# A change to a kernel

A Trainium2 kernel in raw Bass. Each change is traced through the code before it is run; then its result is given, and at the end why.

## The inputs

From the reference program:

~~~python
kernel_name = 'mk_hybrid_d1_jaxref_r4_9d0803'
~~~

The reference program's inputs, by name, type and shape:

~~~text
L0_attn_a_x: float32 [2, 2048, 256]
L0_attn_a_Wq: float32 [256, 256]
L0_attn_a_bq: float32 [256]
L0_attn_a_Wk: float32 [256, 64]
L0_attn_a_bk: float32 [64]
L0_attn_a_Wv: float32 [256, 64]
L0_attn_a_bv: float32 [64]
L0_attn_a_Wo: float32 [256, 256]
L0_attn_a_bo: float32 [256]
L0_attn_b_Wq: float32 [256, 256]
L0_attn_b_Wk: float32 [256, 256]
L0_attn_b_Wv: float32 [256, 256]
L0_attn_b_Wo: float32 [256, 256]
L0_attn_b_Wg1: float32 [256, 16]
L0_attn_b_Wg2: float32 [16, 256]
L0_attn_b_ln_w: float32 [256]
L0_attn_b_ln_b: float32 [256]
L0_ffn_cn_w1: float32 [256, 256]
L0_ffn_cn_b1: float32 [256]
L0_ffn_cn_w2: float32 [256, 128]
L0_ffn_cn_b2: float32 [128]
L0_ffn_cn_w3: float32 [128, 64]
L0_ffn_cn_b3: float32 [64]
L0_ffn_cn_w4: float32 [64, 1]
L0_ffn_cn_b4: float32 [1]
L0_ffn_gc_w1: float32 [256, 128]
L0_ffn_gc_b1: float32 [128]
L0_ffn_gc_w2: float32 [128, 64]
L0_ffn_gc_b2: float32 [64]
L0_ffn_gc_w3: float32 [64, 1]
L0_ffn_gc_b3: float32 [1]
L0_ffn_adaptive_range: float32 [1]
~~~

## The kernel

This version passes the check below. Parts that the changes do not touch are left out, as marked.

~~~python
from contextlib import ExitStack
import numpy as np
import concourse.bass as bass
from concourse import mybir
F32 = mybir.dt.float32
BF16 = mybir.dt.bfloat16
ACT = mybir.ActivationFunctionType
ALU = mybir.AluOpType
AX_X = mybir.AxisListType.X
P = 128
BATCH, SEQ, DIM = 2, 2048, 256
TOKENS = BATCH * SEQ
KT = DIM // P
CH = 512
NCH = TOKENS // CH
# ... lines 16 to 19 left out
CPG = SEQ // CH
# ... lines 21 to 24 left out
QT = CH // P
KC = SEQ // CH
MAXU = GROUP * QT * KC
REDUCED = MAXU + 1
SWAPS = (MAXU // 2, MAXU // 2 + 2)
EARLY = (STEPS - KV_HEADS) * GROUP
HALF = P // 2
JP = GROUP // 2
COARSE = 4 * HD
FINE = 2 * HD
FINE_M = FINE + 2
# ... lines 36 to 40 left out
CYCLES = 3
FN = CYCLES * NCH
AHEAD = 16
# ... lines 44 to 51 stand in the diff
def hybrid_block(nc, x, wq, bq, wk, bk, wv, bv, wo, bo, lq, lk, lv, lo, g1, g2, ln_w, ln_b,
                 c1, d1, c2, d2, c3, d3, c4, d4, e1, f1, e2, f2, e3, f3, ar,
                 ident_in, cos_in, sin_in, causal_in, head_in, diag_in, sign_in, out):
    with ExitStack() as ctx:
        def sb(name, shape, dt=F32):
            return ctx.enter_context(nc.sbuf_tensor(name, shape, dt))
        def sem(name):
# ... lines 59 to 64 stand in the diff
        X = sb("X", [P, TILES, DIM])
        YT = sb("YT", [P, KT, TOKENS])
        ident = sb("ident", [P, P])
# ... lines 68 to 72 left out
        c1_s = sb("c1_s", [P, KT, DIM])
        c2_s = sb("c2_s", [P, KT, P])
        c3_s = sb("c3_s", [P, 64])
        c4_s = sb("c4_s", [P, P])
        e1_s = sb("e1_s", [P, KT, P])
        e2_s = sb("e2_s", [P, 64])
        e3_s = sb("e3_s", [64, P])
        last_c = sb("last_c", [P, 2])
# ... lines 81 to 86 left out
        g2_s = sb("g2_s", [HD, DIM])
        cos_s = sb("cos_s", [P, TPB, HD // 2])
# ... lines 89 to 95 stand in the diff
        half_b = sb("half_b", [P, 2])
        coup = sb("coup", [P, 4])
# ... lines 98 to 126 left out
        for at_, v in ((D1, d1), (LW, ln_w), (LB, ln_b)):
            for kt in range(KT):
                weights.append((bias[:, at_ + kt:at_ + kt + 1], col(v[kt * P:(kt + 1) * P])))
        xn = sb("xn", [P, 2, 4, DIM])
# ... lines 131 to 141 stand in the diff
        o_sb = sb("o_sb", [P, 2, CH])
        mx = sb("mx", [P, 2, MAXU])
# ... lines 144 to 151 left out
        cb = sb("cb", [P, BATCH])
        WORK = 13 * 1024
        work = sb("work", [P, WORK])
        at = [0]
        def take(*shape, dt=F32):
            n = int(np.prod(shape))
            words = n if dt == F32 else n // 2
            ap = work[:, at[0]:at[0] + words]
            at[0] += words
            assert at[0] <= WORK, at[0]
            if dt != F32:
                ap = ap.bitcast(dt)
            names = "abcd"[:len(shape)]
            return ap.rearrange(f"p ({' '.join(names)}) -> p {' '.join(names)}", **dict(zip(names, shape)))
# ... lines 166 to 172 stand in the diff
        def part(c, pt):
            return (part_a if c < CPG else part_b)[:, c % 2, pt]
# ... lines 175 to 179 left out
        ka, qa = take(2, SEQ, dt=BF16), take(2, JP, CH, dt=BF16)
        def prob(u):
            return YT[:, u % 8 // CPG, u % CPG * CH:(u % CPG + 1) * CH]
# ... lines 183 to 190 stand in the diff
        rt = take(4, 2 * HEADS, HD // 2)
        gate, v_x = take(2, DIM), take(2, HEADS, 32)
        k_t, q_t = take(2, KT, P), take(2, KT, P)
# ... lines 194 to 198 left out
        on_t = take(2, KT, P)
        stats = sb("stats", [P, 6])
        mv = sb("mv", [P, 2, 2])
# ... lines 202 to 231 stand in the diff
            return s // (CPG * KV_HEADS) * KV_HEADS + s % KV_HEADS
        bank_of, after_of = [], []
        oldest, used = [0, 1, 2], {b: b - 4 for b in range(3)}
        for x_ in range(MAXU):
            b_ = oldest[1 if x_ in SWAPS else 0]
            oldest = [o for o in oldest if o != b_] + [b_]
            bank_of.append(b_)
            after_of.append(used[b_] + 1)
            used[b_] = x_
        assert oldest == [0, 1, 2]
# ... lines 242 to 248 stand in the diff
            return 3 if c < FREE else 6
        def buffer_of(c):
            return c // CPG * 2 + c % 2
        def stored(eng, pt, c):
            if c >= 0:
                eng.wait_ge(p_st[pt][buffer_of(c)], STORED * (c % CPG // 2 + 1))
                eng.wait_ge(k_st[pt][buffer_of(c)], 16 * (c % CPG // 2 + 1))
        def tiles(c):
            return slice(4 * c, 4 * c + 4)
# ... lines 258 to 261 left out
        def through_tiles(eng, visit):
# ... lines 263 to 269 left out
            with eng.Fori(0, (TPB - 4) // 2) as i:
                visit(2 * i + TPB + 2, 0, 2 * i + 4)
# ... lines 272 to 277 stand in the diff
        block = ctx.enter_context(nc.Block())
        @block.sync
        def _(sp):
            xr = x.rearrange("b (c t p) f -> (b c) p t f", t=4, p=P)
            yr = out.rearrange("b (c t p) f -> (b c) p t f", t=4, p=P)
            sp.dma_start(ident[:], ident_in).then_inc(id_ld, 16)
            for c in range(NCH):
                sp.dma_start(X[:, tiles(c), :], xr[c]).then_inc(x_ld[c], 16)
                if c == 1:
                    for dst, src in first_weights:
                        sp.dma_start(dst, src).then_inc(w0_ld, 16)
# ... lines 289 to 316 left out
            def load_negated(p):
                for g in range(2):
                    for b in range(QT):
                        row, of = g * HALF + FINE, 32 * b + g * NEG // 2
# ... lines 321 to 416 left out
            sp.wait_ge(den_inv, 2)
# ... lines 418 to 428 stand in the diff
            def turn_rows(st, c, kt):
                g = st * NCH + c
                if st == 0:
                    wait(pe, n_y, 2 * c + kt if c > FREE else 2 * (c - 2) + kt + 1)
                elif st == 2:
                    pe.wait_ge(n_y, 2 * (g - 2) + kt + 1)
                elif c >= 1:
                    pe.wait_ge(n_y, 2 * (g - 1) + kt + 1)
# ... lines 437 to 440 left out
            def turn_chunk(st, c):
                pe.wait_ge(n_xn, st * NCH + c + 1)
                for kt in range(KT):
                    turn_rows(st, c, kt)
# ... lines 445 to 456 left out
            def project_values(c, *those):
                wait(pe, p_val, c)
                for t in those:
                    for kt in range(KT):
                        tok = c * CH + t * P
# ... lines 462 to 476 left out
            def max_mm(i, p, x):
# ... lines 478 to 482 left out
                rows = slice(g * HALF, g * HALF + COARSE)
# ... lines 484 to 508 left out
            def step(i, p, ahead, before=True):
# ... lines 510 to 517 left out
                def scores(t, jp):
# ... lines 519 to 526 left out
                    for g in range(2):
                        rows = slice(g * HALF, g * HALF + FINE_M)
# ... lines 529 to 595 left out
            def feed_forward(k):
                base, pairs = k * FN, k * FN // 2
                def global_net(layer, b):
                    done = 6 * k + 3 * b + layer
                    wait(pe, f_ga, done)
                    if layer == 0:
                        pe.wait_ge(f_sum, 2 * k + b + 1)
                        for kt in range(KT):
                            m = mm(ps[:, 7, 0:1], e1_s[:, kt, :], gm[:, kt, b:b + 1], start=kt == 0, stop=kt == KT - 1)
                    if layer == 1:
                        m = mm(ps[0:64, 7, 0:1], e2_s[:], gh1[:, b:b + 1], start=True, stop=True)
# ... lines 607 to 623 stand in the diff
                        pe.wait_ge(f_a1, base + n)
# ... lines 625 to 691 stand in the diff
                wait(pe, l_r, n - 2)
                for kt in range(KT):
                    m = mm(ps[:, 0, :], y_st8[:, p, kt, :], lqk_s[:, kt, :], start=kt == 0, stop=kt == KT - 1)
                m.then_inc(l_qk, 1)
# ... lines 696 to 708 left out
            def energy(n, p):
# ... lines 710 to 713 left out
                for kt in range(KT):
                    for i in range(4):
                        rows = slice(32 * i, 32 * i + 32)
# ... lines 717 to 740 left out
            def rows(n):
# ... lines 742 to 762 left out
            def pipeline(n, p, place):
# ... lines 764 to 780 left out
                if is_tile(n - 1):
# ... lines 782 to 788 stand in the diff
            through_tiles(pe, pipeline)
# ... lines 790 to 795 left out
        def _(act):
            fn = act.activation
            def put_row(st, c, kt):
                act.wait_ge(n_t, 2 * (st * NCH + c) + kt + 1)
                act.copy(YT[:, kt, ch(c)], ps[:, turn_bank(st, c, kt), :]).then_inc(n_y, 1)
            def put_rows(st, c):
                for kt in range(KT):
                    put_row(st, c, kt)
# ... lines 804 to 845 left out
            def step(i, p, before=True):
                s = 2 * i + p
                for t in range(KTILES):
                    for j in range(GROUP):
# ... lines 850 to 853 left out
                        fn(prob(u), ps[:, S_BANK + u % S_RING, :], ACT.Exp, scale=HD ** -0.5).then_inc(exp_ok, 1)
# ... lines 855 to 862 left out
                step(i, 1)
# ... lines 864 to 870 stand in the diff
                m.then_inc(n_xn, 1)
            def feed_forward(k):
                base, pairs = k * FN, k * FN // 2
                def global_net(layer, b):
                    act.wait_ge(f_g, 6 * k + 3 * b + layer + 1)
                    if layer == 0:
                        fn(gh1[:, b:b + 1], ps[:, 7, 0:1], ACT.Gelu, bias=bias[:, F1:F1 + 1], scale=1.0 / SEQ).then_inc(f_ga, 1)
                    if layer == 1:
# ... lines 879 to 920 stand in the diff
                    for b in range(BATCH):
                        if n == GLOBAL_AT[b] + 2:
# ... lines 923 to 944 stand in the diff
                fn(qk_a[:, p, :], ps[:, 0, :], ACT.Silu).then_inc(l_silu, 1)
            def values_gate(n, p):
# ... lines 947 to 953 left out
                fn(gate[:, p, :], ps[:, 1, DIM:2 * DIM], ACT.Tanh, scale=0.5).then_inc(l_gate, 1)
# ... lines 955 to 963 left out
            def affine(n, p):
                act.wait_ge(l_y, n + 1)
                wait(act, l_w, n - 1)
                for kt in range(KT):
                    m = fn(on_t[:, p, kt, :], ps[:, 7, kt * P:(kt + 1) * P], ACT.Identity,
                           bias=bias[:, LB + kt:LB + kt + 1], scale=bias[:, LW + kt:LW + kt + 1])
# ... lines 970 to 998 left out
        def _(dve):
# ... lines 1000 to 1005 stand in the diff
                wait(dve, n_mv, g - 1)
                for t in range(4):
                    m = dve.bn_stats(bn6[:, c % 2, t], X[:, 4 * c + t, :])
# ... lines 1009 to 1016 stand in the diff
            def scaled(st, c):
                g = st * NCH + c
                dve.wait_ge(n_rs, g + 1)
                wait(dve, n_t, 2 * (g - 1))
# ... lines 1021 to 1023 left out
                m.then_inc(n_xn, 1)
            def chunk_sum(k, v):
                dve.wait_ge(n_y, 2 * ((2 * k + 1) * NCH + v + 1))
                dve.tensor_reduce(gmc[:, :, v:v + 1], YT[:, :, ch(v)], AX_X, ALU.add).then_inc(f_csum, 1)
            def batch_sum(k, b):
                dve.wait_ge(f_csum, k * NCH + CPG * (b + 1))
                dve.tensor_reduce(gm[:, :, b:b + 1], gmc[:, :, CPG * b:CPG * (b + 1)], AX_X, ALU.add).then_inc(f_sum, 1)
# ... lines 1031 to 1058 left out
            dve.wait_ge(w0_ld, 16 * len(first_weights))
            for c in range(FREE):
                scaled(0, c + 2)
                if c + 3 < NCH:
                    dve.wait_ge(x_ld[c + 3], 16)
                    moments_of(0, c + 3)
                residue(c)
# ... lines 1066 to 1081 stand in the diff
            def negated_high(s, last=False):
                dve.wait_ge(a_max, REDUCED * (s + 1) + (0 if last else 1))
                wait(dve, nm_t, s)
                dve.tensor_scalar(negq[:].rearrange("p (g r a) -> p g r a", g=2, r=2)[:, :, 0, :],
                                  mxq[:].rearrange("p (g a) -> p g a", g=2), -1.0, None, ALU.mult).then_inc(nm_hi, 1)
            def negated_low(s):
                dve.wait_ge(nm_hi, s + 1)
                parts = negq[:].rearrange("p (g r a) -> p g r a", g=2, r=2)
                dve.scalar_tensor_tensor(out=parts[:, :, 1, :], in0=mxq[:].rearrange("p (g a) -> p g a", g=2), scalar=-1.0,
                                         in1=parts[:, :, 0, :], op0=ALU.mult, op1=ALU.subtract).then_inc(nm_low, 1)
# ... lines 1092 to 1095 left out
            def maxima(s, p, before=True):
                for x in range(MAXU):
                    at_ = (x % 2 * JP * QT + x // 2 // KC) * KC + x // 2 % KC
# ... lines 1099 to 1127 left out
            def add_attention(c):
                dve.wait_ge(o_mm, c + 1)
                for h in range(2):
                    own = slice(4 * c + 2 * h, 4 * c + 2 * h + 2)
# ... lines 1132 to 1161 left out
            scaled(1, 6)
            chunk_sum(0, 4)
# ... lines 1164 to 1212 stand in the diff
                return v[:, :, 0, :], v[:, :, 1, :]
# ... lines 1214 to 1306 left out
        def _(pool):
            def root(st, c):
                g = st * NCH + c
# ... lines 1310 to 1323 stand in the diff
                pool.tensor_tensor(X[:, tiles(c), :], X[:, tiles(c), :],
                                   bo_s[:].rearrange("p (a n) -> p a n", a=1).broadcast_to((P, 4, DIM)), ALU.add).then_inc(n_bo, 1)
            def residue(c):
                pool.wait_ge(p_act, 3 * (c + 1))
                pool.tensor_tensor(qkf(c), qkf(c), part(c, 0), ALU.subtract).then_inc(p_res, 1)
            def low(c):
# ... lines 1330 to 1336 stand in the diff
            for pt in range(3):
                for c in (CPG - 2, CPG - 1):
                    stored(pool, pt, c)
            pool.wait_ge(p_low, CPG)
# ... lines 1341 to 1353 left out
            pool.wait_ge(w_ld, 16 * len(weights))
# ... lines 1355 to 1358 left out
            pool.wait_ge(n_bo, NCH)
            with pool.Fori(1, STEPS // 2) as i:
                values(2 * i, 0)
# ... lines 1362 to 1367 stand in the diff
                wait(pool, l_vg, n - 1)
                pool.tensor_copy(y_st8[:, p], YT[:, :, bass.ds(n * P, P)]).then_inc(l_ys, 1)
# ... lines 1370 to 1386 left out
            for n in range(TILES - 4, TILES):
# ... lines 1388 to 1390 left out
                for c in {TILES - 3: (0,), TILES - 2: (1,)}.get(n, ()):
# ... lines 1392 to 1397 stand in the diff
        'L0_ffn_cn_w1', 'L0_ffn_cn_b1', 'L0_ffn_cn_w2', 'L0_ffn_cn_b2', 'L0_ffn_cn_w3', 'L0_ffn_cn_b3',
# ... lines 1399 to 1432 left out
~~~

## The check

Each version is built for the chip and then run in the instruction-level simulator with its race detector on. The run must end, and the outputs must be finite and agree with the reference within bounds. A version can fail by a data race, a semaphore race, a deadlock, NaN or inf, wrong values, a read of memory that it has not written, or a refusal by the build. The simulator fills memory that was never written with NaN and refuses most reads of bytes that still belong to an earlier tile.

## Change 1, to the kernel above

~~~diff
--- before.py
+++ after.py
@@ -44,8 +44,9 @@
 NEG = 2 * GROUP * QT
 S_BANK, S_RING = 3, 4
 GLOBAL_AT = (5, 9)
-Y_LAG = 6
 LAG = 3
+U_LAG, N_LAG, R_LAG = 6, 7, 8
+ORDER = tuple((y, c) for y in range(CYCLES) for c in range(NCH))
 TILES = TOKENS // P
 TPB = SEQ // P
 HPK = P // HD
@@ -59,6 +60,7 @@
             return ctx.enter_context(nc.semaphore(name))
         q_scr = nc.dram_tensor("q_scr", [STEPS, GROUP, 3, HD, CH], BF16, kind="Internal").ap()
         k_scr = nc.dram_tensor("k_scr", [NKV, 3, HD, SEQ], BF16, kind="Internal").ap()
+        z_scr = nc.dram_tensor("z_scr", [2, CYCLES - 1, TOKENS], F32, kind="Internal").ap()
         o_scr = nc.dram_tensor("o_scr", [STEPS, GROUP, 32, CH], F32, kind="Internal").ap()
         inv_scr = nc.dram_tensor("inv_scr", [STEPS * GROUP, CH], F32, kind="Internal").ap()
         ps = ctx.enter_context(nc.psum_tensor("ps", [P, 8, CH], F32))
@@ -89,7 +91,8 @@
         sin_s = sb("sin_s", [P, TPB, HD // 2])
         causal = sb("causal", [P, P])
         head = sb("head", [P, HPK])
-        minus = sb("minus", [P, P])
+        ct_s = sb("ct_s", [P, KT, DIM])
+        w4_s = sb("w4_s", [P, 2])
         diag = sb("diag", [P, HEADS, HD])
         bias = sb("bias", [P, 20])
         BQ, BK, BO, D1, D2, D3, D4, F1, F2, F3, AR, LW, LB, SG = 0, 2, 3, 5, 7, 8, 9, 10, 11, 12, 13, 14, 16, 18
@@ -131,11 +134,24 @@
         bn6 = sb("bn6", [P, 2, 4, 6])
         moments = sb("moments", [P, NCH, 4, 2])
         var4 = sb("var4", [P, NCH, 4])
-        root4 = sb("root4", [P, NCH, 4])
-        shift4 = sb("shift4", [P, NCH, 4])
+        norm4 = sb("norm4", [P, NCH, 2, 4])
+        root4, shift4 = norm4[:, :, 0, :], norm4[:, :, 1, :]
         eps4 = sb("eps4", [P, 4])
         mhalf4 = sb("mhalf4", [P, 4])
         minus4 = sb("minus4", [P, 4])
+        one4 = sb("one4", [P, 2, 4])
+        z_tok = sb("z_tok", [P, 2, NCH, 4])
+        z_end = sb("z_end", [P, NCH, 4])
+        c_tok = sb("c_tok", [P, 2, 2, 4])
+        prod4 = sb("prod4", [P, 2, 4])
+        ab4 = sb("ab4", [P, 2, 2, 4])
+        own4 = sb("own4", [P, NCH, 2, 4])
+        own1 = sb("own1", [P, NCH, 2, 4])
+        turn4 = sb("turn4", [P, NCH, 2, 4])
+        c_end = sb("c_end", [P, 2, 4])
+        mix4 = sb("mix4", [P, 2, 2, 2, 4])
+        v4 = sb("v4", [P, NCH, 2, 4])
+        u4 = sb("u4", [P, NCH, 2, 4])
         vals = sb("vals", [P, NKV, KTILES, 32])
         den = sb("den", [P, CH])
         den_last = sb("den_last", [P, (P - EARLY) * CH // P])
@@ -166,7 +182,8 @@
         qkf_a = take(2, 3, CH)
         part_a = take(2, 3, 3, CH, dt=BF16)
         projections_end = at[0]
-        qkf_b = [take(3, CH), sb("qkf_b", [P, 3, CH])[:]]
+        qkf_last = sb("qkf_b", [P, 3, CH])
+        qkf_b = [take(3, CH), qkf_last[:]]
         part_b = sb("part_b", [P, 2, 3, 3, CH], BF16)
         def qkf(c):
             return qkf_a[:, c % 2] if c < CPG else qkf_b[c % 2]
@@ -183,8 +200,15 @@
         at[0] = WORK - 2 * SEQ
         a_in, a_inv = take(2, KT, CH), take(2, KT, CH)
         at[0] = 0
-        h1, h2, h3 = take(2, KT, CH), take(4, CH), take(2, CH)
-        th, cs, tw = take(NCH, CH), take(4, CH), take(2, KT, CH)
+        th, h1, h2, h3 = take(NCH, CH), take(2, KT, CH), take(4, CH), take(2, CH)
+        cs, tw = take(4, CH), take(2, KT, CH)
+        first = [vals[:].rearrange("p a b d -> p (a b d)"),
+                 part_b[:].rearrange("p a b c n -> p (a b c n)")[:, 0:2 * CPG * KT * CH].bitcast(F32)]
+        first = [f.rearrange("p (c k n) -> p c k n", c=CPG, k=KT) for f in first]
+        turned_x = [o_sb[:].rearrange("p a n -> p (a n)"), qkf_last[:, 0:2].rearrange("p a n -> p (a n)")]
+        turned_x = [u.rearrange("p (t q n) -> p t q n", t=4, q=4) for u in turned_x]
+        def summed(c):
+            return first[c // CPG][:, c % CPG]
         at[0] = 0
         y_st8 = take(2, KT, P)
         qk_a, qk_r = take(2, 2 * DIM), take(2, 2 * DIM)
@@ -202,30 +226,29 @@
         var_e = sb("var_e", [P, 2])
         rstd = sb("rstd", [P, 2])
         parity = sb("parity", [P, 2])
-        def turned_by(c):
-            return th[:, 2 * (c - 4):2 * (c - 4) + 2, :] if c in (4, 5) else tw[:, c % 2]
         def v_heads(p, kt):
             pairs = v_x[:, p, kt * HPK:(kt + 1) * HPK].rearrange("p (i a) d -> p i (a d)", a=2)
             return bass.AP(pairs.tensor, pairs.offset, [pairs.ap[0], pairs.ap[1], [32 + HD, 2], [1, HD]])
-        names = """id_ld w0_ld w_ld consts cols c_dve c_neg n_bn n_mv n_ve n_rs n_sm n_sh n_xn n_t n_y n_bo
+        names = """id_ld w0_ld w_ld consts cols c_dve c_tw n_bn n_mv n_ve n_rs n_sm n_sh n_xn n_t n_y n_bo
             p_mm p_act p_res p_mid p_low p_val v_ones kb_ones a_mm a_max
             nm_hi nm_low nm_t m_ld qk_mm exp_ok pv_mm o_ev v_st den_ld den_inv inv_st o_norm o_mm
-            o_res w_gt w_ge w_gm w_gs f_csum f_sum f_g f_ga f_cb f_h1 f_a1 f_h2 f_a2 f_h3 f_a3 f_z f_th f_cs f_tw f_up f_out
+            o_res w_gt w_ge w_gm w_gs f_csum f_sum f_g f_ga f_cb f_h1 f_a1 f_h2 f_a2 f_h3 f_a3 f_z f_th f_cs f_tw f_up f_out f_as f_d z_st f_pre f_pa f_co f_ze f_c3 f_cm f_mx f_u f_v
             l_par l_vz l_ys l_qk l_vg l_silu l_v l_gate l_rt l_rope l_t l_kt l_qt l_qx l_e l_em
             l_o l_s l_sx l_oe l_ot l_r l_bn l_mv l_ve l_rs l_n l_y l_ye l_w l_x
-            y_tr y_st """.split()
+            y_st """.split()
         S = {n: sem(n) for n in names}
-        (id_ld, w0_ld, w_ld, consts, cols, c_dve, c_neg, n_bn, n_mv, n_ve, n_rs, n_sm, n_sh, n_xn, n_t, n_y, n_bo,
+        (id_ld, w0_ld, w_ld, consts, cols, c_dve, c_tw, n_bn, n_mv, n_ve, n_rs, n_sm, n_sh, n_xn, n_t, n_y, n_bo,
          p_mm, p_act, p_res, p_mid, p_low, p_val, v_ones, kb_ones, a_mm, a_max,
          nm_hi, nm_low, nm_t, m_ld, qk_mm, exp_ok, pv_mm, o_ev, v_st, den_ld, den_inv, inv_st, o_norm, o_mm,
-         o_res, w_gt, w_ge, w_gm, w_gs, f_csum, f_sum, f_g, f_ga, f_cb, f_h1, f_a1, f_h2, f_a2, f_h3, f_a3, f_z, f_th, f_cs, f_tw, f_up, f_out,
+         o_res, w_gt, w_ge, w_gm, w_gs, f_csum, f_sum, f_g, f_ga, f_cb, f_h1, f_a1, f_h2, f_a2, f_h3, f_a3, f_z, f_th, f_cs, f_tw, f_up, f_out, f_as, f_d, z_st, f_pre, f_pa, f_co, f_ze, f_c3, f_cm, f_mx, f_u, f_v,
          l_par, l_vz, l_ys, l_qk, l_vg, l_silu, l_v, l_gate, l_rt, l_rope, l_t, l_kt, l_qt, l_qx, l_e, l_em,
          l_o, l_s, l_sx, l_oe, l_ot, l_r, l_bn, l_mv, l_ve, l_rs, l_n, l_y, l_ye, l_w, l_x,
-         y_tr, y_st, ) = [S[n] for n in names]
+         y_st, ) = [S[n] for n in names]
         qa_ld, qb_ld, o_st, o_ld = (
             [sem(f"{n}{p}") for p in range(2)] for n in ("qa_ld", "qb_ld", "o_st", "o_ld"))
         p_st, k_st = ([[sem(f"{n}{pt}{p}") for p in range(4)] for pt in range(3)] for n in ("p_st", "k_st"))
         x_ld = [sem(f"x_ld{c}") for c in range(NCH)]
+        zt_ld = [sem(f"zt_ld{q}") for q in range(NCH // 2)]
         def ch(c):
             return slice(c * CH, (c + 1) * CH)
         def kv_of(s):
@@ -242,7 +265,7 @@
         def turn_bank(st, c, kt):
             if st == 0 and c > FREE:
                 return 7
-            return (4 + 2 * (c % 2) + kt, 5 + kt, 1 + 2 * (c % 2) + kt, 5 + kt)[st]
+            return (4 + 2 * (c % 2) + kt, 5 + kt, (5 + kt, 1 + 6 * kt)[c % 2], 5 + kt)[st]
         def qk_bank(c, n):
             return n if c < FREE else 3 + n
         def value_bank(c):
@@ -272,6 +295,16 @@
                 visit(2 * i + TPB + 3, 1, 2 * i + 5)
             for n in range(TILES - 2, TILES + 2):
                 visit(n, n % 2, 0)
+        def firsts(n):
+            return sum(y < CYCLES - 1 for y, _ in ORDER[:n])
+        def updates(n):
+            return sum(y > 0 for y, _ in ORDER[:n])
+        def middles(n):
+            return sum(0 < y < CYCLES - 1 for y, _ in ORDER[:n])
+        def b_bank(c):
+            return 5 * (c % 2)
+        def at_end(n):
+            return 0 <= n < FN and ORDER[n][0] == CYCLES - 1
         def wait(eng, s, value):
             if not isinstance(value, int) or value > 0:
                 eng.wait_ge(s, value)
@@ -418,11 +451,25 @@
             sp.dma_start(inv_scr[EARLY:P].rearrange("r (a n) -> (r a) n", a=P // (P - EARLY)), den_last[:]).then_inc(inv_st, 16)
             sp.wait_ge(inv_st, 32)
             load_inverses(NCH - 1)
+            def by_token(k, y, q):
+                j = (k * (CYCLES - 1) + y) * NCH // 2 + q
+                own = slice(2 * q, 2 * q + 2)
+                tokens = z_scr[k, y, 2 * q * CH:(2 * q + 2) * CH]
+                sp.wait_ge(f_th, 2 * (j + 1))
+                sp.dma_start(tokens.rearrange("(a c n) -> a c n", a=1, c=2), th[0:1, own, :]).then_inc(z_st, 16)
+                sp.wait_ge(z_st, 16 * (j + 1))
+                wait(sp, f_pre, k * NCH // 2)
+                wait(sp, zt_ld[q], 16 * (2 * k + y))
+                sp.dma_start(z_tok[:, y, own, :].rearrange("p c t -> p (c t)"),
+                             tokens.rearrange("(x p) -> p x", p=P), allow_slow_non_contiguous=True).then_inc(zt_ld[q], 16)
+            for k in range(2):
+                for y in range(CYCLES - 1):
+                    for q in range(NCH // 2):
+                        by_token(k, y, q)
             for c in range(NCH):
-                for h in range(2):
-                    sp.wait_ge(f_out, 2 * (NCH + c) + h + 1)
-                    sp.dma_start(yr[c][:, 2 * h:2 * h + 2], X[:, 4 * c + 2 * h:4 * c + 2 * h + 2, :]).then_inc(y_st, 16)
-            sp.wait_ge(y_st, 16 * 2 * NCH)
+                sp.wait_ge(f_out, NCH + c + 1)
+                sp.dma_start(yr[c], X[:, tiles(c), :]).then_inc(y_st, 16)
+            sp.wait_ge(y_st, 16 * NCH)
         @block.tensor
         def _(pe):
             mm = pe.matmul
@@ -607,17 +654,21 @@
                     if layer == 2:
                         m = mm(ps[:, 7, 0:1], e3_s[:], gh2[0:64, b:b + 1], start=True, stop=True)
                     m.then_inc(f_g, 1)
-                def layers(n, pair, c, has):
-                    if has(0):
-                        if has(-NCH):
-                            pe.wait_ge(f_up, base + n - NCH + 1)
+                def layers(n, pair, has):
+                    if has(0) and ORDER[n][0] < CYCLES - 1:
+                        y, c = ORDER[n]
+                        if y == 0:
+                            pe.wait_ge(n_y, 2 * ((2 * k + 1) * NCH + c + 1))
+                            wait(pe, f_as, k * NCH + c)
+                            w, b_ = c1_s, 0
                         else:
-                            pe.wait_ge(n_y, 2 * ((2 * k + 1) * NCH + n + 1))
-                        if has(-1):
-                            pe.wait_ge(f_a1, base + n)
+                            pe.wait_ge(f_as, (k + 1) * NCH)
+                            pe.wait_ge(c_tw, 2)
+                            wait(pe, f_d, k * NCH + c - 1)
+                            w, b_ = ct_s, b_bank(c)
                         for mt in range(KT):
                             for kt in range(KT):
-                                m = mm(ps[:, mt, :], c1_s[:, kt, mt * P:(mt + 1) * P], YT[:, kt, ch(c)],
+                                m = mm(ps[:, b_ + mt, :], w[:, kt, mt * P:(mt + 1) * P], YT[:, kt, ch(c)],
                                        start=kt == 0, stop=kt == KT - 1)
                         m.then_inc(f_h1, 1)
                     if has(-1):
@@ -625,67 +676,52 @@
                         if has(-2):
                             pe.wait_ge(f_a2, base + n - 1)
                         for kt in range(KT):
-                            m = mm(ps[:, 2, :], c2_s[:, kt, :], h1[:, (c - 1) % 2, kt, :], start=kt == 0, stop=kt == KT - 1)
+                            m = mm(ps[:, 2, :], c2_s[:, kt, :], h1[:, (n - 1) % 2, kt, :], start=kt == 0, stop=kt == KT - 1)
                         m.then_inc(f_h2, 1)
-                    if c % 2 == 1 and has(-3) and has(-2):
+                    if n % 2 == 1 and has(-3) and has(-2):
                         pe.wait_ge(f_a2, base + n - 1)
                         if has(-5):
-                            pe.wait_ge(f_th, base + n - 3)
+                            wait(pe, f_th, k * 2 * NCH + firsts(n - 3))
+                            wait(pe, f_ze, k * NCH // 2 + (n - 3 - firsts(n - 3)) // 2)
                         for o in range(2):
-                            m = mm(ps[64 * o:64 * o + 64, 3, :], c3_s[:], h2[:, (c - 3 + o) % 4, :], start=True, stop=True)
+                            m = mm(ps[64 * o:64 * o + 64, 3, :], c3_s[:], h2[:, (n - 3 + o) % 4, :], start=True, stop=True)
                         m.then_inc(f_h3, 1)
-                    if c % 2 == 0 and has(-4) and has(-3):
+                    if n % 2 == 0 and has(-4) and has(-3):
                         pe.wait_ge(f_a3, pairs + pair - 1)
-                        for o in range(2):
-                            rows = slice(64 * o, 64 * o + 64)
-                            m = mm(ps[:, 4 - o, :], c4_s[rows, :], h3[rows, (c // 2) % 2, :], start=True, stop=True)
+                        slot = (n // 2) % 2
+                        if at_end(n - 4):
+                            pe.wait_ge(cols, 3)
+                            for t in range(4):
+                                m = mm(ps[:, 4, 2 * t:2 * t + 2], h3[:, slot, t * P:(t + 1) * P], w4_s[:], start=True, stop=True)
+                        else:
+                            for o in range(2):
+                                rows = slice(64 * o, 64 * o + 64)
+                                m = mm(ps[:, 4 - o, :], c4_s[rows, :], h3[rows, slot, :], start=True, stop=True)
                         m.then_inc(f_z, 1)
                 st = 2 * k + 1
                 if k == 0:
                     turn_chunk(st, 0)
                     turn_chunk(st, 1)
                     pe.wait_ge(o_res, NCH - 1)
-                for n in range(FN + LAG):
+                for n in range(FN + R_LAG + 1):
                     for b in range(BATCH):
                         if 0 <= n - GLOBAL_AT[b] < 3:
                             global_net(n - GLOBAL_AT[b], b)
-                    layers(n, n // 2, n % NCH, lambda d: 0 <= n + d < FN)
+                    layers(n, n // 2, lambda d: 0 <= n + d < FN)
                     if k == 0 and n == 3:
                         out_projection(NCH - 1)
                     if n + 2 < NCH:
                         if k == 0 and n + 2 == 5:
                             pe.wait_ge(o_res, NCH)
                         turn_chunk(st, n + 2)
-                    back = n - (FN - NCH + Y_LAG)
-                    if 0 <= back < 2:
-                        rejoin(k, back)
-                pe.wait_ge(f_th, base + FN)
-                pe.wait_ge(c_neg, 1)
-                for c in range(2, NCH):
-                    rejoin(k, c)
-                    if k == 0 and c >= 3:
-                        turn_chunk(2, c - 3)
-                if k == 0:
-                    turn_chunk(2, NCH - 3)
-                    project_qk(0, 0)
-                    turn_chunk(2, NCH - 2)
-                    project_qk(1, 1)
-                    turn_chunk(2, NCH - 1)
-            def rejoin(k, c):
-                pe.wait_ge(f_up, (k + 1) * FN - NCH + c + 1)
-                for h in range(2):
-                    if c >= 1:
-                        pe.wait_ge(f_out, 2 * (k * NCH + c - 1) + h + 1)
-                    for t in (2 * h, 2 * h + 1):
-                        for kt in range(KT):
-                            tok = c * CH + t * P
-                            to = ps[:, 5 + h, (t % 2) * DIM + kt * P:(t % 2) * DIM + (kt + 1) * P]
-                            if c < 2:
-                                m = pe.transpose(to, YT[:, kt, tok:tok + P], ident[:])
-                            else:
-                                mm(to, YT[:, kt, tok:tok + P], ident[:], start=True, stop=False)
-                                m = mm(to, turned_by(c)[:, kt, t * P:(t + 1) * P], (ident, minus)[kt][:], start=False, stop=True)
-                    m.then_inc(y_tr, 1)
+                    if k == 0 and at_end(n - R_LAG):
+                        c = ORDER[n - R_LAG][1]
+                        if c == 0:
+                            pe.wait_ge(f_d, NCH)
+                            pe.wait_ge(f_ga, 6)
+                        if c >= NCH - 2:
+                            project_qk(c - (NCH - 2), c - (NCH - 2))
+                        turn_chunk(2, c)
             def project_qk(n, p):
                 pe.wait_ge(l_ys, n + 1)
                 wait(pe, l_silu, n)
@@ -782,7 +818,7 @@
                     norm_turn(n - 1, 1 - p)
             feed_forward(0)
             pe.wait_ge(f_ga, 6)
-            pe.wait_ge(f_out, 2 * NCH)
+            pe.wait_ge(f_ze, NCH // 2)
             pe.wait_ge(n_y, 2 * 3 * NCH)
             turn(0, 0)
             project_vg(0, 0)
@@ -864,7 +900,7 @@
             collect(STEPS - 1, STEPS // 2 - 1, 1)
             def spread(st, c):
                 g = st * NCH + c
-                act.wait_ge(n_sh, g - 2 * NCH + 1)
+                act.wait_ge(n_sh, g - NCH + 1)
                 act.wait_ge(n_t, 2 * (g - 1))
                 for t in range(4):
                     m = fn(xn[:, c % 2, t], X[:, 4 * c + t, :], ACT.Identity, bias=shift4[:, c, t:t + 1], scale=root4[:, c, t:t + 1])
@@ -879,42 +915,62 @@
                         fn(gh2[0:64, b:b + 1], ps[0:64, 7, 0:1], ACT.Gelu, bias=bias[0:64, F2:F2 + 1]).then_inc(f_ga, 1)
                     if layer == 2:
                         fn(gth[:, b:b + 1], ps[:, 7, 0:1], ACT.Tanh, bias=half_b[:, 1:2], scale=0.5).then_inc(f_ga, 1)
-                def layers(n, pair, c, has):
+                def layers(n, pair, has):
                     if has(0):
-                        act.wait_ge(f_h1, base + n + 1)
+                        y, c = ORDER[n]
+                        if y == 0:
+                            act.wait_ge(f_h1, k * 2 * NCH + firsts(n + 1))
+                        else:
+                            act.wait_ge(f_up, k * 2 * NCH + updates(n + 1))
                         if has(-2):
                             act.wait_ge(f_h2, base + n - 1)
                         for mt in range(KT):
-                            m = fn(h1[:, c % 2, mt, :], ps[:, mt, :], ACT.Gelu, bias=bias[:, D1 + mt:D1 + mt + 1])
+                            m = fn(h1[:, n % 2, mt, :], ps[:, mt, :] if y == 0 else summed(c)[:, mt, :], ACT.Gelu,
+                                   bias=bias[:, D1 + mt:D1 + mt + 1])
                         m.then_inc(f_a1, 1)
+                        if y == 0:
+                            act.copy(summed(c), ps[:, 0:KT, :]).then_inc(f_as, 1)
                     if has(-1):
                         act.wait_ge(f_h2, base + n)
                         if has(-5):
-                            act.wait_ge(f_h3, pairs + pair - 1 - (c + 1) % 2)
-                        fn(h2[:, (c - 1) % 4, :], ps[:, 2, :], ACT.Gelu, bias=bias[:, D2:D2 + 1]).then_inc(f_a2, 1)
-                    if c % 2 == 1 and has(-3) and has(-2):
+                            act.wait_ge(f_h3, pairs + pair - 1 - (n + 1) % 2)
+                        fn(h2[:, (n - 1) % 4, :], ps[:, 2, :], ACT.Gelu, bias=bias[:, D2:D2 + 1]).then_inc(f_a2, 1)
+                    if n % 2 == 1 and has(-3) and has(-2):
                         act.wait_ge(f_h3, pairs + pair)
                         if has(-7):
                             act.wait_ge(f_z, pairs + pair - 2)
-                        fn(h3[:, (c // 2 - 1) % 2, :], ps[:, 3, :], ACT.Gelu, bias=bias[:, D3:D3 + 1]).then_inc(f_a3, 1)
-                    if c % 2 == 0 and has(-4) and has(-3):
+                        fn(h3[:, (n // 2 - 1) % 2, :], ps[:, 3, :], ACT.Gelu, bias=bias[:, D3:D3 + 1]).then_inc(f_a3, 1)
+                    if n % 2 == 0 and has(-4) and has(-3):
                         act.wait_ge(f_z, pairs + pair - 1)
-                        for o in range(2):
-                            fn(th[:, (c - 4 + o) % NCH, :], ps[:, 4 - o, :], ACT.Tanh, bias=half_b[:, 0:1], scale=0.5).then_inc(f_th, 1)
+                        c = ORDER[n - 4][1]
+                        if at_end(n - 4):
+                            fn(z_end[:, c:c + 2, :], ps[:, 4, 0:8].rearrange("p (t o) -> p o t", o=2), ACT.Tanh,
+                               bias=half_b[:, 0:1], scale=0.5).then_inc(f_ze, 1)
+                        else:
+                            wait(act, z_st, 16 * (k * NCH + firsts(n - 3) // 2 - NCH // 2))
+                            for o in range(2):
+                                fn(th[:, c + o, :], ps[:, 4 - o, :], ACT.Tanh, bias=half_b[:, 0:1], scale=0.5).then_inc(f_th, 1)
                 def coupled(*those):
                     for n in those:
-                        c, b = n % NCH, n % NCH // CPG
-                        act.wait_ge(f_th, base + n + 1)
+                        c, b = ORDER[n][1], ORDER[n][1] // CPG
+                        act.wait_ge(f_th, k * 2 * NCH + firsts(n + 1))
                         act.wait_ge(f_cb, 2 * k + b + 1)
-                        wait(act, f_up, base + n - 3)
+                        wait(act, f_up, k * 2 * NCH + firsts(n + 1) - 4)
                         fn(cs[:, c % 4, :], th[:, c, :], ACT.Identity, bias=cb[:, b:b + 1], scale=coup[:, 1:2]).then_inc(f_cs, 1)
+                def turned_rows(c):
+                    act.wait_ge(f_mx, k * NCH // 2 + c // 2 + 1)
+                    wait(act, f_out, k * NCH + c - 1)
+                    for t in range(4):
+                        m = fn(turned_x[c % 2][:, t], X[:, 4 * c + t, :].rearrange("p (q n) -> p q n", q=4), ACT.Identity,
+                               bias=u4[:, c, 1, t:t + 1], scale=u4[:, c, 0, t:t + 1])
+                    m.then_inc(f_u, 1)
                 st = 2 * k + 1
                 if k == 0:
                     put_rows(st, 0)
                     put_rows(st, 1)
                     act.wait_ge(w_ld, 16 * len(weights))
-                    act.wait_ge(c_dve, 3)
-                for n in range(FN + LAG):
+                    act.wait_ge(c_dve, 2)
+                for n in range(FN + R_LAG + 1):
                     for b in range(BATCH):
                         if 0 <= n - GLOBAL_AT[b] < 3:
                             global_net(n - GLOBAL_AT[b], b)
@@ -923,22 +979,23 @@
                             coupled(CPG * b, CPG * b + 1)
                     if k == 1 and n + 2 < NCH:
                         spread(st, n + 2)
-                    layers(n, n // 2, n % NCH, lambda d: 0 <= n + d < FN)
+                    layers(n, n // 2, lambda d: 0 <= n + d < FN)
                     for b in range(BATCH):
                         if n == GLOBAL_AT[b] + 2:
                             coupled(CPG * b + 2, CPG * b + 3)
-                    if n % 2 == 0 and n - 4 >= NCH:
+                    if n % 2 == 0 and n >= 4 and ORDER[min(n - 4, FN - 1)][0] == 1:
                         coupled(n - 4, n - 3)
                     if n + 2 < NCH:
                         put_rows(st, n + 2)
-                if k == 0:
-                    for c in range(NCH + 1):
-                        if c < NCH:
-                            spread(2, c)
-                        if c >= 1:
-                            put_rows(2, c - 1)
-                        if c >= NCH - 2 and c < NCH:
+                    if at_end(n - U_LAG):
+                        turned_rows(ORDER[n - U_LAG][1])
+                    if k == 0 and at_end(n - N_LAG):
+                        spread(2, ORDER[n - N_LAG][1])
+                    if k == 0 and at_end(n - R_LAG):
+                        c = ORDER[n - R_LAG][1]
+                        if c >= NCH - 2:
                             queries_keys(c - (NCH - 2), c - (NCH - 2))
+                        put_rows(2, c)
             def queries_keys(n, p):
                 act.wait_ge(l_qk, n + 1)
                 wait(act, l_rope, n - 1)
@@ -1000,6 +1057,10 @@
             dve.memset(eps4[:], EPS).then_inc(consts, 1)
             dve.memset(mhalf4[:], -0.5).then_inc(consts, 1)
             dve.memset(minus4[:], -1.0).then_inc(consts, 1)
+            dve.memset(one4[:, 0, :], 1.0)
+            dve.memset(one4[:, 1, :], 0.0)
+            dve.memset(w4_s[0:64, 1:2], 0.0)
+            dve.memset(w4_s[64:P, 0:1], 0.0).then_inc(consts, 1)
             dve.memset(vals[:, :, :, HD:32], 1.0).then_inc(v_ones, 1)
             def moments_of(st, c):
                 g = st * NCH + c
@@ -1009,8 +1070,8 @@
                 m.then_inc(n_bn, 1)
                 dve.wait_ge(n_bn, g + 1)
                 wait(dve, n_rs, g - NCH + 1)
-                if st == 3:
-                    dve.wait_ge(n_sh, c + 1)
+                if st >= 2:
+                    dve.wait_ge(n_sh, g - 2 * NCH + 1)
                 for t in range(4):
                     m = dve.bn_aggr(moments[:, c, t], bn6[:, c % 2, t])
                 m.then_inc(n_mv, 1)
@@ -1066,16 +1127,17 @@
                 put_values(c)
                 low(c)
             dve.wait_ge(w_ld, 16 * len(weights))
-            dve.tensor_scalar(minus[:], ident[:], -1.0, None, ALU.mult).then_inc(c_neg, 1)
+            dve.tensor_scalar(ct_s[:, 0, :], c1_s[:, 1, :], bias[:, SG:SG + 1], -1.0, ALU.mult, ALU.mult).then_inc(c_tw, 1)
+            dve.tensor_scalar(ct_s[:, 1, :], c1_s[:, 0, :], bias[:, SG:SG + 1], None, ALU.mult).then_inc(c_tw, 1)
+            dve.tensor_copy(w4_s[0:64, 0:1], last_c[0:64, 0:1])
+            dve.tensor_copy(w4_s[64:P, 1:2], last_c[64:P, 0:1])
             dve.tensor_copy(c4_s[:], last_c[:, 0:1].broadcast_to((P, P))).then_inc(cols, 1)
-            dve.tensor_copy(e3_s[:], last_c[0:64, 1:2].broadcast_to((64, P))).then_inc(cols, 1)
+            dve.tensor_copy(e3_s[:], last_c[0:64, 1:2].broadcast_to((64, P))).then_inc(cols, 2)
             dve.tensor_scalar(half_b[:, 0:1], bias[:, D4:D4 + 1], 0.5, None, ALU.mult)
             dve.tensor_scalar(half_b[:, 1:2], bias[:, F3:F3 + 1], 0.5, None, ALU.mult).then_inc(c_dve, 1)
-            dve.tensor_tensor(coup[:, 0:1], bias[:, AR:AR + 1], bias[:, SG:SG + 1], ALU.mult).then_inc(c_dve, 1)
-            dve.wait_ge(c_dve, 2)
-            dve.tensor_scalar(coup[:, 1:2], coup[:, 0:1], 0.3, None, ALU.mult)
-            dve.tensor_scalar(coup[:, 2:3], bias[:, SG:SG + 1], 0.1, None, ALU.mult)
-            dve.tensor_scalar(coup[:, 3:4], coup[:, 0:1], 0.7, None, ALU.mult).then_inc(c_dve, 1)
+            dve.memset(coup[:, 2:3], 0.1)
+            dve.tensor_scalar(coup[:, 1:2], bias[:, AR:AR + 1], 0.3, None, ALU.mult)
+            dve.tensor_scalar(coup[:, 3:4], bias[:, AR:AR + 1], 0.7, None, ALU.mult).then_inc(c_dve, 1)
             def row_maxima(s, p):
                 dve.wait_ge(a_max, REDUCED * (s + 1) - 1)
                 dve.tensor_reduce(mxq[:], mx[:, p].rearrange("p (a b) -> p a b", b=KC), AX_X, ALU.max).then_inc(a_max, 1)
@@ -1164,49 +1226,65 @@
             scaled(1, 7)
             def feed_forward(k):
                 base = k * FN
-                def update(n, c):
-                    p = c % 2
-                    dve.wait_ge(f_cs, base + n + 1)
-                    to = tw[:, p]
-                    if n >= FN - NCH + 2:
-                        to = turned_by(c)
-                        if c < 4:
-                            dve.wait_ge(f_up, base + n - 1)
-                        if c >= 6:
-                            dve.wait_ge(y_tr, 2 * (k * NCH + c - 4) + 2)
-                        dve.tensor_tensor(to[:, 0, :], cs[:, c % 4, :], YT[:, 1, ch(c)], ALU.mult).then_inc(f_tw, 1)
-                        dve.tensor_tensor(to[:, 1, :], cs[:, c % 4, :], YT[:, 0, ch(c)], ALU.mult).then_inc(f_up, 1)
-                        return
-                    dve.tensor_tensor(to[:, 0, :], cs[:, c % 4, :], YT[:, 1, ch(c)], ALU.mult)
-                    dve.tensor_tensor(to[:, 1, :], cs[:, c % 4, :], YT[:, 0, ch(c)], ALU.mult).then_inc(f_tw, 1)
-                    dve.wait_ge(f_tw, base + n + 1)
-                    dve.tensor_tensor(YT[:, 0, ch(c)], YT[:, 0, ch(c)], tw[:, p, 0, :], ALU.add)
-                    dve.tensor_tensor(YT[:, 1, ch(c)], YT[:, 1, ch(c)], tw[:, p, 1, :], ALU.subtract).then_inc(f_up, 1)
+                def update(n):
+                    y, c = ORDER[n]
+                    p, done = n % 2, k * 2 * NCH + updates(n + 1)
+                    before = ORDER.index((y - 1, c))
+                    by = cs[:, c % 4, :].rearrange("p (a n) -> p a n", a=1).broadcast_to((P, KT, CH))
+                    own, at_ = YT[:, :, ch(c)], b_bank(c)
+                    dve.wait_ge(f_cs, k * 2 * NCH + firsts(before + 1))
+                    if y == 1:
+                        dve.wait_ge(f_h1, k * 2 * NCH + firsts(n + 1))
+                        dve.tensor_tensor(own, by, summed(c), ALU.mult)
+                        dve.tensor_tensor(tw[:, p], ps[:, at_:at_ + KT, :], by, ALU.mult).then_inc(f_tw, 1)
+                    else:
+                        dve.tensor_tensor(tw[:, p], own, by, ALU.mult).then_inc(f_tw, 1)
+                    dve.wait_ge(f_tw, done)
+                    dve.tensor_tensor(summed(c), summed(c), tw[:, p], ALU.add).then_inc(f_up, 1)
+                    if y == 1:
+                        dve.tensor_tensor(own, ps[:, at_:at_ + KT, :], own, ALU.subtract).then_inc(f_d, 1)
+                def last_coupling(q):
+                    b, own, done = q // 2, slice(2 * q, 2 * q + 2), k * NCH // 2 + q + 1
+                    by = c_end[:].rearrange("p c (a t) -> p c a t", a=1).broadcast_to((P, 2, 2, 4))
+                    dve.wait_ge(f_ze, done)
+                    dve.tensor_scalar(c_end[:], z_end[:, own, :], coup[:, 1:2], cb[:, b:b + 1], ALU.mult, ALU.add).then_inc(f_c3, 1)
+                    dve.wait_ge(f_c3, done)
+                    dve.wait_ge(f_pre, done)
+                    dve.tensor_tensor(mix4[:, 0], own4[:, own], by, ALU.mult)
+                    dve.tensor_tensor(mix4[:, 1], turn4[:, own], by, ALU.mult).then_inc(f_cm, 1)
+                    dve.wait_ge(f_cm, done)
+                    dve.tensor_tensor(v4[:, own], own1[:, own], mix4[:, 1], ALU.subtract)
+                    dve.tensor_tensor(u4[:, own], turn4[:, own], mix4[:, 0], ALU.add).then_inc(f_mx, 1)
+                def joined(c):
+                    done = k * NCH + c + 1
+                    quarters = X[:, tiles(c), :].rearrange("p t (q n) -> p t q n", q=4)
+                    dve.wait_ge(f_u, done)
+                    for t in range(4):
+                        m = dve.tensor_scalar(X[:, 4 * c + t, :], X[:, 4 * c + t, :], v4[:, c, 0, t:t + 1], v4[:, c, 1, t:t + 1],
+                                              ALU.mult, ALU.add)
+                    m.then_inc(f_v, 1)
+                    dve.wait_ge(f_v, done)
+                    for q, of, op in ((0, 2, ALU.add), (1, 3, ALU.subtract), (2, 0, ALU.subtract), (3, 1, ALU.add)):
+                        m = dve.tensor_tensor(quarters[:, :, q, :], quarters[:, :, q, :], turned_x[c % 2][:, :, of, :], op)
+                    m.then_inc(f_out, 1)
+                    if k == 0:
+                        dve.wait_ge(f_out, done)
                 chunk_sum(k, 5)
                 batch_coupling(k, 0)
-                for n in range(FN - NCH):
-                    update(n, n % NCH)
-                    if n < 2:
-                        chunk_sum(k, 6 + n)
-                    if n == 1:
-                        batch_sum(k, 1)
-                    if n == CPG - 1:
+                for v in (6, 7):
+                    chunk_sum(k, v)
+                batch_sum(k, 1)
+                for n in range(NCH, FN + N_LAG + 1):
+                    if n < FN:
+                        update(n)
+                    if n == NCH + CPG - 1:
                         batch_coupling(k, 1)
-                for c in range(NCH + 4):
-                    if c < NCH:
-                        update(FN - NCH + c, c)
-                    if 2 <= c < NCH + 2:
-                        rejoined(k, c - 2)
-                    if k == 0 and 3 <= c < NCH + 3:
-                        moments_of(2, c - 3)
-            def rejoined(k, c):
-                for h in range(2):
-                    own = slice(4 * c + 2 * h, 4 * c + 2 * h + 2)
-                    dve.wait_ge(y_tr, 2 * (k * NCH + c) + h + 1)
-                    dve.tensor_tensor(X[:, own, :], ps[:, 5 + h, :].rearrange("p (t n) -> p t n", t=2), X[:, own, :],
-                                      ALU.add).then_inc(f_out, 1)
-                if k == 0:
-                    dve.wait_ge(f_out, 2 * (c + 1))
+                    if n % 2 == 0 and at_end(n - 4):
+                        last_coupling(ORDER[n - 4][1] // 2)
+                    if at_end(n - U_LAG):
+                        joined(ORDER[n - U_LAG][1])
+                    if k == 0 and at_end(n - U_LAG):
+                        moments_of(2, ORDER[n - U_LAG][1])
             feed_forward(0)
             def halves(ap):
                 v = ap.rearrange("p (h a e) -> p h a e", a=2, e=HD // 2)
@@ -1310,14 +1388,14 @@
                 pool.wait_ge(n_mv, g + 1)
                 wait(pool, n_xn, g - NCH + 1)
                 pool.tensor_tensor(var4[:, c], moments[:, c].rearrange("p t a -> p a t")[:, 1, :], eps4[:], ALU.add).then_inc(n_ve, 1)
-                if st >= 2:
+                if st >= 1:
                     pool.tensor_tensor(shift4[:, c], moments[:, c].rearrange("p t a -> p a t")[:, 0, :], minus4[:],
                                        ALU.mult).then_inc(n_sm, 1)
                 pool.wait_ge(n_ve, g + 1)
                 pool.tensor_tensor(root4[:, c], var4[:, c], mhalf4[:], ALU.pow).then_inc(n_rs, 1)
-                if st >= 2:
+                if st >= 1:
                     pool.wait_ge(n_rs, g + 1)
-                    pool.wait_ge(n_sm, g - 2 * NCH + 1)
+                    pool.wait_ge(n_sm, g - NCH + 1)
                     pool.tensor_tensor(shift4[:, c], shift4[:, c], root4[:, c], ALU.mult).then_inc(n_sh, 1)
             def add_bias(c):
                 pool.wait_ge(n_xn, c + 1)
@@ -1330,7 +1408,7 @@
                 pool.wait_ge(p_mid, c + 1)
                 stored(pool, 2, c - 2)
                 pool.tensor_tensor(part(c, 2), qkf(c), part(c, 1), ALU.subtract).then_inc(p_low, 1)
-            pool.wait_ge(consts, 3)
+            pool.wait_ge(consts, 4)
             for c in range(NCH):
                 root(0, c)
             pool.wait_ge(n_rs, NCH)
@@ -1362,6 +1440,32 @@
                 values(2 * i + 1, 1)
             for c in range(NCH):
                 root(1, c)
+            def token_parts(k, q):
+                b, own, done = q // 2, slice(2 * q, 2 * q + 2), 4 * (k * NCH // 2 + q)
+                whole = (P, 2, 2, 4)
+                pool.wait_ge(zt_ld[q], 16 * 2 * (k + 1))
+                pool.wait_ge(f_cb, 2 * k + b + 1)
+                pool.wait_ge(n_sh, 2 * k * NCH + 2 * q + 2)
+                wait(pool, f_mx, k * NCH // 2)
+                pool.tensor_tensor(c_tok[:], z_tok[:, :, own, :], coup[:, 1:2].rearrange("p (a b c) -> p a b c", a=1, b=1)
+                                   .broadcast_to(whole), ALU.mult).then_inc(f_co, 1)
+                pool.wait_ge(f_co, done + 1)
+                pool.tensor_tensor(c_tok[:], c_tok[:], cb[:, b:b + 1].rearrange("p (a b c) -> p a b c", a=1, b=1)
+                                   .broadcast_to(whole), ALU.add).then_inc(f_co, 1)
+                pool.wait_ge(f_co, done + 2)
+                pool.tensor_tensor(prod4[:], c_tok[:, 0], c_tok[:, 1], ALU.mult)
+                pool.tensor_tensor(ab4[:, 1], c_tok[:, 0], c_tok[:, 1], ALU.add).then_inc(f_co, 1)
+                pool.wait_ge(f_co, done + 3)
+                pool.tensor_tensor(ab4[:, 0], one4[:, 0:1, :].broadcast_to((P, 2, 4)), prod4[:], ALU.subtract).then_inc(f_co, 1)
+                pool.wait_ge(f_co, done + 4)
+                alpha, beta = (ab4[:, i].rearrange("p c (a t) -> p c a t", a=1).broadcast_to(whole) for i in range(2))
+                pool.tensor_tensor(own4[:, own], norm4[:, own], alpha, ALU.mult).then_inc(f_pa, 1)
+                pool.tensor_tensor(turn4[:, own], norm4[:, own], beta, ALU.mult)
+                pool.wait_ge(f_pa, done // 4 + 1)
+                pool.tensor_tensor(own1[:, own], own4[:, own], one4[:].rearrange("p (a b) t -> p a b t", a=1).broadcast_to(whole),
+                                   ALU.add).then_inc(f_pre, 1)
+            for q in range(NCH // 2):
+                token_parts(0, q)
             def columns(n, p):
                 if isinstance(n, int):
                     pool.wait_ge(n_y, 2 * min(2 * NCH + n // 4 + 1, 3 * NCH))
@@ -1392,6 +1496,8 @@
                     root(3, c)
             for c in range(2, NCH):
                 root(3, c)
+            for q in range(NCH // 2):
+                token_parts(1, q)
 _INS = ['L0_attn_a_x', 'L0_attn_a_Wq', 'L0_attn_a_bq', 'L0_attn_a_Wk', 'L0_attn_a_bk', 'L0_attn_a_Wv',
         'L0_attn_a_bv', 'L0_attn_a_Wo', 'L0_attn_a_bo', 'L0_attn_b_Wq', 'L0_attn_b_Wk', 'L0_attn_b_Wv',
         'L0_attn_b_Wo', 'L0_attn_b_Wg1', 'L0_attn_b_Wg2', 'L0_attn_b_ln_w', 'L0_attn_b_ln_b',
~~~

### Trace

1. The diff, hunk by hunk.
   - Constants: `Y_LAG` becomes `U_LAG, N_LAG, R_LAG = 6, 7, 8`, and `ORDER` has 24 (cycle, chunk) pairs.
   - DRAM `z_scr`; SBUF `ct_s`, `w4_s` and small per-token tiles; `minus` goes.
   - The work area is reordered to `th, h1, h2, h3, cs, tw`; `summed` lies on `vals` and `part_b`, `turned_x` on `o_sb` and `qkf_b`.
   - Semaphores: `c_neg` and `y_tr` go; `c_tw`, `f_as … f_v`, `z_st` and `zt_ld` arrive. `f_out` is one per chunk.
   - `turn_bank` for stage 2 is (5,6) or (1,7).
   - SP gains `by_token`; the output is one DMA per chunk.
   - PE: first-layer work for cycles 0 and 1 only, and `rejoin` goes. ACT: `summed` copy, `z_end`, `turned_rows`. DVE: new `update`, `last_coupling`, `joined`. Pool: `shift4` from stage 1, `token_parts`.

2. Space in `work`. In words: th 4096, h1 2048, h2 2048, h3 1024, which is 9216; cs 2048 and tw 2048 reach 13312. WORK is 13·1024 = 13312, so `assert at[0] <= WORK` holds. cs and tw keep offset 9216. New named tiles add about 4 KiB and `minus` gives back 512 bytes; the SBUF total cannot be formed.

3. Semaphores and constants. The names make 107; with 8, 24, 8 and 4 listed ones that is 151, below 256. `consts` gets a fourth increment and Pool waits for 4, after the `one4` and `w4_s` memsets on DVE. `cols` goes 1, then +2, and PE waits for 3; both `w4_s` copies precede those increments. The Trainium skill speaks of compute increments of 1; nothing printed settles whether a 2 is refused.

4. Algebra. With J the signed swap, cycle 1 needs cᵀJy. `ct_s[:,0] = -c1[1]·s` and `ct_s[:,1] = c1[0]·s` give it. In `update(8)`, `own = by*summed` takes the old sum A, `tw = ps*by`, then `summed += tw`, and `own = ps - own` gives B − c0·A. Cycle 2 adds c1·(B − c0·A), which agrees with J² = −1. At the end, 1 − c0c1 and c0 + c1 are mixed with c2 as `v4` and `u4`. The quarter signs of `joined` fit s = +1 on partitions 0–63 and −1 above; the contents of `sign_in` are not printed. No wrong value found here.

5. PSUM banks. For cycle 1, `b_bank(c)` is 0 or 5. PE waits `f_as, (k+1)*NCH`, so ACT has finished with banks 0 and 1. `f_d, k*NCH + c - 1` covers chunk c − 2: at c=2 it is 1, at c=7 it is 6. Stage 2 starts at n=24 with `pe.wait_ge(f_d, NCH)` and `f_ga, 6`, which release banks 1, 5, 6 and 7. Later turns wait on `n_y` of chunk g − 2, the previous user of that pair. `z_end` uses four `start=True` matmuls on disjoint columns of bank 4. The skill's PSUM page warns that a start clears the whole bank's bits, but none of these accumulates. Closed.

6. Does the pipeline stall? At ACT n=11, `coupled(4, 5)` needs `f_cb`, produced after `update(11)`. That needs the fourth cycle-1 PE result, issued at PE n=11 after waits on ACT work of n≤10. At n=12, `coupled(8)` needs `f_up` ≥ 5, which is `update(12)`, again from PE n=12. At n=30, `project_qk(0,0)` waits `l_ys`, fed by chunk 0's `n_y` from n=24 and by Pool's preceding work; the moments of chunk 7 come from DVE n=29, which needs only ACT n=29. No cycle appears in the printed lines.

7. The tiles `summed` and `turned_x`. `summed(c)` is written by ACT before cycle 1 begins (`f_as`). DVE reads it after `f_h1`, which stands behind that wait. `turned_x[c % 2]` is rewritten after `wait(act, f_out, k * NCH + c - 1)`, covering chunk c − 2. Closed.

8. `th` is now read by DMA as well. The reader is `sp.wait_ge(f_th, 2 * (j + 1))` followed by a DMA from `th[0:1, own, :]` with `.then_inc(z_st, 16)`. For k=0, y=0, q=0 this is j=0: it reads slots 0 and 1, and its completion takes `z_st` to 16. The writer is `fn(th[:, c + o, :], …)`, guarded by `wait(act, z_st, 16 * (k * NCH + firsts(n - 3) // 2 - NCH // 2))`. Does this guard cover the DMA that last read those slots?

9. Trips of that guard with k=0.
   - n=4: `firsts(1)//2 - 4 = -4`, no wait; the slots are new.
   - n=12: `ORDER[8] = (1, 0)`, so slots 0 and 1 are written again. `firsts(9) = 9`, 9//2 = 4, minus 4 is 0. `wait` skips values not above 0. The DMA j=0 needs 16.
   - n=14: slots 2 and 3; `firsts(11)//2 - 4 = 1`, so 16 is awaited, while j=1 needs 32.
   - n=18: slots 6 and 7; `firsts(15)//2 - 4 = 3`, so 48 is awaited, while j=3 needs 64.
   
   Pair m replaces pair m − 4, whose DMA is done at 16·(m − 3); the code awaits 16·(m − 4). The guard is one DMA short each time.

10. Is there another path from the DMA's completion to ACT at n=12? `z_st` is also awaited by SP itself. `zt_ld[q]` reaches Pool in `token_parts(0, q)` only at `16 * 2`, which requires the cycle-1 DMA too, later than this write. DVE learns of it through `f_pre` in `last_coupling` at n=20. The semaphores ACT awaits up to n=12, `f_h1`, `f_h2`, `f_h3`, `f_z`, `f_up`, `f_cb`, come from PE and DVE, whose printed waits there include none on SP's token DMAs. So none of the printed waits orders them. The bytes overlap: partition 0, slots 0 and 1. By the skill's DMA page only the full completion count shows that a transfer is finished, so `f_th` at issue proves nothing about the read's end.

11. k=1, n=4: the guard asks 16·4, while j=4 needs 80. Here Pool waited for every `zt_ld` of k=0, and that passes through `f_pre` and `joined` into the stage-3 data, so it is ordered. At k=1, n=12 the guard asks 16·8 and 16·9 is needed; the gap returns.

12. Weighing. The unordered pair of step 9 exists on every schedule: the cycle-0 token DMA reads `th` while ACT's cycle-1 tanh may overwrite it. A happens-before detector reports it even if the DMA usually finishes first. Remaining doubts, the +2 on `cols` and unseen SBUF totals, rest on unprinted facts. The forecast is a data race on `th`, in the first feed-forward.

Verdict before the run: it fails with a data race (chance of passing: 14 in 100).

### Result

The version failed with a data race.

~~~text
RaceCondition: Single-core race (core 0)
WRITE(work) without proper synchronization with prior op READ(work) that updates z_st to 16, but this WRITE only waited on z_st >= 0. The prior op is SDMA packets on HWDGE queue of SP (qSPDynamicHW) engines 0 (#1730 on engine 0).
Prior Instruction I-736 :  SP DMACopy wait:S[f_th]>=2 out=[dt.float32@z_scr_set:[[1024, 1], [1, 1024]]] in=[dt.float32@work_set:[[13312, 1], [1, 1024]]] queue=qSPDynamicHW mode=Copy oob_is_err=True cce_op=AluOpType.bypass single_packet=False ant_dge_precooked=True  update:S[z_st]+=16
Current Instruction I-7645 : ACT Activation wait:S[f_z]>=5 out=[dt.float32@work_set:[[13312, 128], [1, 512]]] in=[dt.float32@ps_set+2048:[[4096, 128], [1, 512]], dt.float32@half_b_set:[[2, 128], [1, 1]], 0.5, 0] func=ActivationFunctionType.Tanh  update:S[f_th]++1
~~~

## Trying a fix

Steps 8 to 11 found this fault. I-736 is `by_token` with j=0 (`f_th` 2, `z_st` to 16); I-7645 is the tanh at n=12, where `f_z` is 5 and the guard gives 0. The same line serves k=1, so one added pair mends both.

~~~diff
--- before.py
+++ after.py
@@ -948,5 +948,5 @@
                                bias=half_b[:, 0:1], scale=0.5).then_inc(f_ze, 1)
                         else:
-                            wait(act, z_st, 16 * (k * NCH + firsts(n - 3) // 2 - NCH // 2))
+                            wait(act, z_st, 16 * (k * NCH + firsts(n - 3) // 2 - NCH // 2 + 1))
                             for o in range(2):
                                 fn(th[:, c + o, :], ps[:, 4 - o, :], ACT.Tanh, bias=half_b[:, 0:1], scale=0.5).then_inc(f_th, 1)
~~~

At k=0 the guard now asks 16, 32, 48, 64 at n=12 to 18, and at k=1 it asks 80 to 192, exactly the DMA that last read the slots. Each such DMA needs only earlier `f_th` counts, and SP's `f_pre` wait needs only finished work of k=0, so no deadlock is seen. The main risk is a hidden race on `vals`, `part_b` or `o_sb`, whose earlier users are partly left out. Chance of passing: 71 in 100.

The patched version passed the check.

The run confirms that with one more pair counted nothing else fails the check, so no race on `vals`, `part_b` or `o_sb` showed; it was not run on a chip. The patch cures the fault: each rewrite of a slot pair waits for the DMA that last read it. It gives up only the overlap of that read with the overwriting tanh. For n=4 to 10 of k=1 the order already existed, so only the later trips of k=1 needed it. No other printed place needs mending.

## Why change 1 failed

The deciding rule is on the Trainium skill's DMA page: only the full completion count shows that a transfer is finished. Before the change no printed DMA read `th`; in each cycle ACT wrote it and read it itself in `coupled`. A chip could be harmed, since a delayed read would send cycle-1 values to `z_scr`; the eight trips between the two writes of a slot do not order the read before the second write.

The trace in hindsight. Steps 8 and 9 decided it, and they named the reported pair. Recounted, the guards of 16 at n=14 and 48 at n=18 hold, against needs of 32 and 64. Step 11's 64 against 80 also stands. Step 10's list of what ACT awaits is incomplete: it leaves out at least `f_g`, `n_t`, `c_dve` and `w_ld`, the last of which counts weight loads and comes from neither PE nor DVE. In the printed lines none of these follows the end of a token DMA, so its conclusion holds. It rested on printed waits alone; the message confirms that no left-out wait orders the pair. The patched version settles the doubts of step 12: it keeps the +2 on `cols` and all the SBUF tiles, so neither is refused by the check. It also clears, for the check, the signs left open in step 4.

To carry over. When a DMA on SP's queue becomes a new reader of a reused buffer that a compute engine rewrites, compute its guard at the first reuse: the awaited count must include the DMA that read the very slot about to be written, unless another chain of waits already orders that DMA's completion before the write, as at n=4 to 10 of k=1. A guard that comes to zero orders nothing by itself.
